# Re-planned step order of a raw-Bass attention and FFN layer: score products in bursts of three, most first-half F1 steps moved among them, V evacuation moved to the vector engine, and restacking DMAs shared between the sync and scalar queues

A Trainium2 kernel in raw Bass, reviewed for correctness before it was run.

## The reference

~~~python
import numpy as np
import jax
import jax.numpy as jnp
def _softmax(x, axis=-1):
    return jax.nn.softmax(x, axis=axis)
def _gelu(x):
    return jax.nn.gelu(x, approximate=True)
def _silu(x):
    return jax.nn.silu(x)
def _sigmoid(x):
    return jax.nn.sigmoid(x)
def _layernorm(x, axis=-1, eps=1e-05):
    m = jnp.mean(x, axis=axis, keepdims=True)
    v = jnp.var(x, axis=axis, keepdims=True)
    return (x - m) / jnp.sqrt(v + eps)
def _scatter_add(tgt, idx, src, axis=0):
    return tgt.at[idx].add(src)
def _segment_sum(src, seg, n):
    return jax.ops.segment_sum(src, seg, n)
kernel_name = 'mk_recurrent_d1_jaxref_r8_d03f1b'
def setup_inputs(seed: int=0):
    np.random.seed(seed)
    _w = jnp.asarray
    def _L0_attn_setup():
        import jax, jax.numpy as jnp
        import numpy as np
        B, SQ, H = (2, 256, 256)
        NH = 16
        HN = H // NH
        key = jax.random.key(seed)
        ks = jax.random.split(key, 6)
        query = jax.random.normal(ks[0], (B, SQ, H), dtype=jnp.float32)
        k_in = jax.random.normal(ks[1], (B, SQ, H), dtype=jnp.float32)
        v_in = jax.random.normal(ks[2], (B, SQ, H), dtype=jnp.float32)
        Wqkv = jax.random.normal(ks[3], (3 * H, H), dtype=jnp.float32) * (1.0 / np.sqrt(H))
        Wproj = jax.random.normal(ks[4], (H, H), dtype=jnp.float32) * (1.0 / np.sqrt(H))
        bproj = jnp.zeros((H,), dtype=jnp.float32)
        return {'query': query, 'key': k_in, 'value': v_in, 'Wqkv': Wqkv, 'Wproj': Wproj, 'bproj': bproj}
    _L0_attn_in = _L0_attn_setup()
    def _L0_ffn_setup():
        import jax, jax.numpy as jnp
        import numpy as np
        L, N, E, H, K = (256, 8, 256, 1024, 8)
        key = jax.random.key(seed)
        ks = jax.random.split(key, 6)
        return {'x': jax.random.normal(ks[0], (L, N, E), dtype=jnp.float32), 'proj1': jax.random.normal(ks[1], (H, E), dtype=jnp.float32) * 0.02, 'proj1_bias': jax.random.normal(ks[2], (H,), dtype=jnp.float32) * 0.02, 'proj2': jax.random.normal(ks[3], (E, H), dtype=jnp.float32) * 0.02, 'proj2_bias': jax.random.normal(ks[4], (E,), dtype=jnp.float32) * 0.02, 'gate_w': jax.random.normal(ks[5], (E, K), dtype=jnp.float32)}
    _L0_ffn_in = _L0_ffn_setup()
    _d = {'L0_attn_query': _L0_attn_in['query'], 'L0_attn_key': _L0_attn_in['key'], 'L0_attn_value': _L0_attn_in['value'], 'L0_attn_Wqkv': _L0_attn_in['Wqkv'], 'L0_attn_Wproj': _L0_attn_in['Wproj'], 'L0_attn_bproj': _L0_attn_in['bproj'], 'L0_ffn_proj1': _L0_ffn_in['proj1'], 'L0_ffn_proj1_bias': _L0_ffn_in['proj1_bias'], 'L0_ffn_proj2': _L0_ffn_in['proj2'], 'L0_ffn_proj2_bias': _L0_ffn_in['proj2_bias'], 'L0_ffn_gate_w': _L0_ffn_in['gate_w']}
    _x0 = _d['L0_attn_query']
    _d['L0_attn_query'] = jax.random.normal(jax.random.fold_in(jax.random.key(seed), 1), (4, 256, 256), dtype=_x0.dtype)
    del _x0
    return _d
def reference(L0_attn_query, L0_attn_key, L0_attn_value, L0_attn_Wqkv, L0_attn_Wproj, L0_attn_bproj, L0_ffn_proj1, L0_ffn_proj1_bias, L0_ffn_proj2, L0_ffn_proj2_bias, L0_ffn_gate_w):
    def _L0_attn_ref(query, key, value, Wqkv, Wproj, bproj):
        import jax, jax.numpy as jnp
        import numpy as np
        B, SQ, H = (2, 256, 256)
        NH = 16
        HN = H // NH
        b, sq, h = query.shape
        nh, hn = (NH, HN)
        norm = 1.0 / jnp.sqrt(jnp.asarray(hn, query.dtype))
        x = jnp.transpose(query, (1, 0, 2)).reshape(sq * b, h)
        mixed = x @ Wqkv.T
        mixed = mixed.reshape(sq, b, nh, 3, hn)
        q = mixed[..., 0, :]
        k = mixed[..., 1, :]
        v = mixed[..., 2, :]
        q = q.reshape(sq, b * nh, hn).transpose(1, 0, 2)
        k = k.reshape(sq, b * nh, hn).transpose(1, 0, 2)
        v = v.reshape(sq, b * nh, hn).transpose(1, 0, 2)
        attn = jnp.einsum('gqd,gkd->gqk', q, k) * norm
        attn = jax.nn.softmax(attn, axis=-1)
        ctx = jnp.einsum('gqk,gkd->gqd', attn, v)
        ctx = ctx.reshape(nh, b, sq, hn)
        ctx = jnp.transpose(ctx, (2, 1, 0, 3)).reshape(sq * b, h)
        out = ctx @ Wproj.T + bproj
        out = out.reshape(sq, b, h)
        return jnp.transpose(out, (1, 0, 2))
    def _L0_ffn_ref(x, proj1, proj1_bias, proj2, proj2_bias, gate_w):
        import jax, jax.numpy as jnp
        import numpy as np
        L, N, E, H, K = (256, 8, 256, 1024, 8)
        dst = jnp.argmax(jnp.einsum('lne,ek->lnk', x, gate_w), axis=-1)
        h = jax.nn.gelu(jnp.einsum('lne,he->lnh', x, proj1) + proj1_bias, approximate=False)
        out = jnp.einsum('lnh,eh->lne', h, proj2) + proj2_bias
        del dst
        return out
    x = L0_attn_query
    xn = _layernorm(x, axis=-1)
    s = _L0_attn_ref(xn, L0_attn_key, L0_attn_value, L0_attn_Wqkv, L0_attn_Wproj, L0_attn_bproj)
    g = _silu(_L0_ffn_ref(xn, L0_ffn_proj1, L0_ffn_proj1_bias, L0_ffn_proj2, L0_ffn_proj2_bias, L0_ffn_gate_w))
    x = x + s * g
    return x
_drawn_inputs = setup_inputs
def setup_inputs(seed=0):
    import zlib
    import numpy as np
    out = dict(_drawn_inputs(seed))
    spreads = {'L0_attn_bproj': (0.0, 2.0)}
    factors = {'L0_attn_Wqkv': 6.253,
     'L0_attn_Wproj': 6.218,
     'L0_ffn_proj1': 5.661,
     'L0_ffn_proj1_bias': 8.0,
     'L0_ffn_proj2': 4.859,
     'L0_ffn_proj2_bias': 8.0}
    for name, (base, spread) in spreads.items():
        noise = np.random.default_rng([zlib.crc32(name.encode()), seed]).standard_normal(out[name].shape)
        drawn = base * np.exp(spread * noise) if base else spread * noise
        out[name] = jnp.asarray(drawn.astype(out[name].dtype))
    for name, factor in factors.items():
        out[name] = (out[name] * factor).astype(out[name].dtype)
    return out
~~~

## The kernel before

This version passed the check below.

~~~python
import concourse.bass as bass
from concourse import mybir
from contextlib import ExitStack
B, SQ, E = 4, 256, 256
NH, HN = 16, 16
F = 1024
P = 128
TOK = B * SQ
TT = TOK // P
HALF = TOK // 2
KC = E // P
FC = F // P
EPS = 1e-5
SCALE = HN ** -0.5
HP = NH // 2
GROUPS = B * 4
STK = 48
STM = STK + 2
WARM = 5
AHEAD = 6
VW = HN + 1
PAIRS = [(j, b) for half in range(2) for j in range(HP // 2) for b in (2 * half, 2 * half + 1)]
def build_order():
    order = [("XT", 0), ("XT", 1)] + [("QK", 0, i) for i in range(4)]
    order += [("XT", 2), ("XT", 3)] + [("QK", 1, i) for i in range(4)]
    order += [("V", 0, p) for p in range(2)]
    order += [("F1", n) for n in range(FC)]
    order += [("V", 1, p) for p in range(2)]
    ffn = [("F2", u, part) for u in range(TT) for part in range(4)]
    filler = [(s, 1) for s in ffn[:4 * TT // 2]] + [(("F1", n), 1.9) for n in range(FC, 2 * FC)]
    filler += [(s, 1) for s in ffn[4 * TT // 2:4 * TT // 2 + AHEAD]]
    ffn = ffn[4 * TT // 2 + AHEAD:]
    share = sum(w for _, w in filler) / len(PAIRS)
    at = 0
    for n in range(len(PAIRS)):
        while filler and at < (n + 1) * share - 0.5:
            step, w = filler.pop(0)
            order.append(step)
            at += w
        order += [("S", 2 * n), ("S", 2 * n + 1)]
        if n and PAIRS[n - 1][1] == B - 1:
            order.append(("MT", PAIRS[n - 1][0]))
    assert not filler
    for g in range(GROUPS):
        j, b = divmod(g, B)
        order += [("ST", 2 * g), ("ST", 2 * g + 1)]
        if g >= 1:
            order.append(("PV", g - 1))
        if ffn and (b <= 1 or len(ffn) > 2 * (HP // 2 - 1 - j)):
            order.append(ffn.pop(0))
        if g == 1:
            order.append(("MT", HP // 2 - 1))
        if b == 3:
            order.append(("TURN", 0, j))
        if b == 1 and j >= 1:
            order.append(("TURN", 1, j - 1))
        if b >= 2 and j >= 1:
            u = 2 * (j - 1) + b - 2
            order += [("PJ", u, 0), ("PJ", u, 1)]
        if g == GROUPS - 1:
            order.append(("GATE",))
    assert not ffn
    return order + [("PJ", 6, 0), ("PJ", 7, 0), ("PV", GROUPS - 1), ("TURN", 1, 3), ("PJ", 6, 1), ("PJ", 7, 1)]
def layer_kernel(nc, x, wqkv, w1, b1, w2, b2, wp, bp, out):
    f32, f32r = mybir.dt.float32, mybir.dt.float32r
    ALU, ACT, AX = mybir.AluOpType, mybir.ActivationFunctionType, mybir.AxisListType
    order = build_order()
    def steps(*kinds):
        return [s for s in order if s[0] in kinds]
    ctx = ExitStack()
    with ctx:
        def sem(name):
            return ctx.enter_context(nc.semaphore(name))
        slab = 53184
        arena = ctx.enter_context(nc.sbuf_tensor("arena", [P, slab], f32))
        base = nc.sbuf_base - slab * 4
        used = [0]
        def at(name, shape, dtype, where=None):
            size = 4
            for n in shape[1:]:
                size *= n
            if where is None:
                where = used[0]
                used[0] += (size + 31) // 32 * 32
                assert used[0] <= slab * 4, (name, used[0])
            return nc.alloc_sbuf_tensor_at(name, shape, dtype, offset=base + where)
        KB = 1024
        hT_at = used[0]
        hTh = at("hTh", [P, FC, HALF], f32r)
        hTl_at = used[0]
        hTl = at("hTl", [P, FC, HALF], f32r)
        hG = at("hG", [P, FC, HALF], f32, hTl_at)
        xs = at("xs", [P, TT, E], f32, hT_at)
        stage_at = used[0]
        stage = at("stage", [P, 2, 4, 2, HALF], f32r)
        PT = at("PT", [P, 4, 2, 2, SQ], f32, stage_at)
        ctxn = at("ctxn", [P, KC, SQ], f32, stage_at + 16 * KB)
        ctxT = at("ctxT", [P, KC, SQ], f32, stage_at + 18 * KB)
        wph = at("wph", [P, KC, E], f32r, stage_at + 20 * KB)
        wpl = at("wpl", [P, KC, E], f32r, stage_at + 22 * KB)
        cTh = at("cTh", [P, 2, KC, SQ], f32r, stage_at + 24 * KB)
        cTl = at("cTl", [P, 2, KC, SQ], f32r, stage_at + 28 * KB)
        qs = at("qs", [P, HP, TOK], f32r)
        ks = at("ks", [P, HP, TOK], f32r)
        xTh_at = used[0]
        xTh = at("xTh", [P, KC, TOK], f32r)
        xTl_at = used[0]
        xTl = at("xTl", [P, KC, TOK], f32r)
        xb = at("xb", [P, TT, E], f32, xTh_at)
        fin = at("fin", [P, 4, E], f32, xTl_at)
        bg = at("bg", [P, 2, E], f32, xTl_at + 4 * KB)
        w1h = at("w1h", [P, KC, F], f32r)
        w1l_at = used[0]
        w1l = at("w1l", [P, KC, F], f32r)
        w1_raw = at("w1_raw", [P, KC, F], f32, w1l_at)
        w2h = at("w2h", [P, FC, E], f32r)
        w2l_at = used[0]
        w2l = at("w2l", [P, FC, E], f32r)
        w2_raw = at("w2_raw", [P, FC, E], f32, w2l_at)
        wps = at("wps", [P, KC, E], f32)
        wq_at = used[0]
        wqh = at("wqh", [P, 3, KC, E], f32r)
        wql_at = used[0]
        wql = at("wql", [P, 3, KC, E], f32r)
        wqkv_raw = at("wqkv_raw", [P, 3, KC, E], f32, wql_at)
        gate = at("gate", [P, TT, E], f32, wq_at)
        yh = at("yh", [P, 2, E], f32, wq_at + 8 * KB)
        th = at("th", [P, 2, E], f32, wq_at + 10 * KB)
        VA = at("VA", [P, TT, NH, VW], f32)
        ident = at("ident", [P, P], f32)
        ones = at("ones", [2, SQ], f32)
        warm = at("warm", [P, HALF // 2], f32, stage_at)
        cd = at("cd", [P, 2, SQ], f32)
        b1s = at("b1s", [P, FC], f32)
        b2s = at("b2s", [P, E], f32)
        bps = at("bps", [P, E], f32)
        stats = at("stats", [P, TT, 6], f32)
        mv = at("mv", [P, TT, 2], f32)
        veps = at("veps", [P, TT], f32)
        mhalf = at("mhalf", [P, TT], f32)
        rstd = at("rstd", [P, TT], f32)
        negm = at("negm", [P, HP // 2, 2, 2, 2, B], f32)
        mm = at("mm", [2 * HP * 2, 2, 2, P], f32r)
        rc = at("rc", [P, 2, SQ // 32], f32)
        bank = ctx.enter_context(nc.psum_tensor("bank", [P, 8, HALF], f32))
        x_in = [sem(f"x_in{b}") for b in range(B)]
        wqkv_in = [sem(f"wqkv_in{c}") for c in range(3)]
        w1_in, w2_in, wp_in, bias_in = (sem(n) for n in ("w1_in", "w2_in", "wp_in", "bias_in"))
        x_again = sem("x_again")
        stored = [sem(f"stored{u}") for u in range(TT)]
        ident_set, ident_ready, ones_ready, va_ones, mhalf_set = (
            sem(n) for n in ("ident_set", "ident_ready", "ones_ready", "va_ones", "mhalf_set"))
        wqkv_hi, wqkv_lo, w1_hi, w1_lo, w2_hi, w2_lo = (
            sem(n) for n in ("wqkv_hi", "wqkv_lo", "w1_hi", "w1_lo", "w2_hi", "w2_lo"))
        stats_done, mv_done, veps_done, rstd_done, xn_done = (
            sem(n) for n in ("stats_done", "mv_done", "veps_done", "rstd_done", "xn_done"))
        xt_made, xt_hi, xt_lo = sem("xt_made"), sem("xt_hi"), sem("xt_lo")
        qk_made, qk_hi, qk_lo = sem("qk_made"), sem("qk_hi"), sem("qk_lo")
        v_made, v_out, f1_made, gelu_done = sem("v_made"), sem("v_out"), sem("f1_made"), sem("gelu_done")
        h_hi, h_lo, warm_set = sem("h_hi"), sem("h_lo"), sem("warm_set")
        stacked = [sem(f"stacked{h}") for h in range(2)]
        ones_rows = sem("ones_rows")
        s_made, max_done, st_made, exp_done = sem("s_made"), sem("max_done"), sem("st_made"), sem("exp_done")
        mt_made, m_hi, m_lo = sem("mt_made"), sem("m_hi"), sem("m_lo")
        m_rows = [sem(f"m_rows{j}") for j in range(HP // 2)]
        pv_made, cd_out, rc_done, norm_done = (sem(n) for n in ("pv_made", "cd_out", "rc_done", "norm_done"))
        turned, ct_hi, ct_lo, wp_hi, wp_lo = (sem(n) for n in ("turned", "ct_hi", "ct_lo", "wp_hi", "wp_lo"))
        f2_made, b2_half, yh_done, th_done, gate_done, bg_done, xb_done = (
            sem(n) for n in ("f2_made", "b2_half", "yh_done", "th_done", "gate_done", "bg_done", "xb_done"))
        pj_made, gated, fin_done = sem("pj_made"), sem("gated"), sem("fin_done")
        first_s = order.index(("S", 0))
        ring = ("QK", "V", "F1", "MT")
        def banks():
            home, free, taken, turn, count = {}, {}, {}, 0, {}
            for n, s in enumerate(order):
                kind = s[0]
                if kind in ("GATE", "TURN") or (kind == "F2" and s[2] > 0) or (kind == "PJ" and s[2] > 0):
                    continue
                count[kind] = count.get(kind, 0) + 1
                if kind == "XT":
                    home[s] = (2 * (s[1] % 2), 2 * (s[1] % 2) + 1)
                elif kind in ("S", "ST"):
                    slot = s[1] % (3 if kind == "S" else 2)
                    home[s] = (2 * slot, 2 * slot + 1)
                elif kind == "PV":
                    home[s] = (4 + s[1] % 2,)
                elif (kind in ring and s != ("MT", HP // 2 - 1)) or (kind == "F2" and s[1] < TT // 2):
                    home[s] = (5 + turn % 3,) if n < first_s else (6 + turn % 2,)
                    turn += 1
                elif kind == "F2" or s[:2] == ("PJ", TT - 1):
                    home[s] = (6,)
                else:
                    home[s] = (7,)
                free[s] = list(dict.fromkeys(taken[k] for k in home[s] if k in taken))
                done = {"XT": xt_lo, "QK": qk_lo, "V": v_out, "F1": gelu_done, "F2": yh_done, "MT": m_lo, "S": max_done,
                        "ST": exp_done, "PV": cd_out, "PJ": gated}[kind]
                for k in home[s]:
                    taken[k] = (done, count[kind] * (KC if kind == "XT" else 1))
            return home, free
        home, free = banks()
        def bank_of(*s):
            return bank[:, home[s][0], :]
        def scores_of(*s):
            return bank[:, home[s][0]:home[s][0] + 2, :].rearrange("p a (q c) -> p a q c", q=2)
        block = ctx.enter_context(nc.Block())
        @block.sync
        def _(sp):
            x_t = x.rearrange("(b p t) e -> p b (t e)", p=P, t=2)
            out_t = out.rearrange("(b p t) e -> p b t e", p=P, t=2)
            for b in range(2):
                sp.dma_start(xs[:, 2 * b:2 * b + 2, :], x_t[:, b, :]).then_inc(x_in[b], 16)
            for c in range(3):
                sp.dma_start(wqkv_raw[:, c], wqkv[c]).then_inc(wqkv_in[c], 16)
            for b in range(2, B):
                sp.dma_start(xs[:, 2 * b:2 * b + 2, :], x_t[:, b, :]).then_inc(x_in[b], 16)
            sp.dma_start(w1_raw[:], w1).then_inc(w1_in, 16)
            sp.dma_start(w2_raw[:], w2).then_inc(w2_in, 16)
            for m in range(4):
                for odd in range(2):
                    row, src = 32 * m + HN * odd, 4 * HN * odd + HN * m
                    sp.dma_start(wps[row:row + HN], wp[src:src + HN]).then_inc(wp_in, 16)
            sp.wait_ge(ones_ready, 1)
            for par in range(2):
                sp.dma_start(ks[64 * par + STK:64 * par + STM, :, :].bitcast(f32)
                             .rearrange("p h (b t) -> p (h b) t", t=SQ),
                             ones[0:2, None, :].to_broadcast([2, HP * B, SQ])).then_inc(ones_rows, 16)
            for h in range(2):
                cols = slice(h * HALF, (h + 1) * HALF)
                for i in range(4):
                    stack, parts = (qs, (0, 0, 1)) if i < 2 else (ks, (0, 1, 0))
                    sp.wait_ge(qk_hi, 4 * h + i + 1)
                    sp.wait_ge(qk_lo, 4 * h + i + 1)
                    for n, part in enumerate(parts):
                        row = 64 * (i % 2) + n
                        sp.dma_start(stack[row:row + STK:3, :, cols].bitcast(f32),
                                     stage[:, h, i, part, :].bitcast(f32)).then_inc(stacked[h], 16)
            for j in range(HP // 2):
                if j == 2:
                    sp.wait_ge(f1_made, 2 * FC)
                    sp.dma_start(xb[:].rearrange("p (b t) e -> p b (t e)", t=2), x_t).then_inc(x_again, 16)
                sp.wait_ge(m_hi, j + 1)
                sp.wait_ge(m_lo, j + 1)
                for qt in range(2):
                    for part in range(2):
                        rows = qs[STK + part:P:64, 2 * j:2 * j + 2, :].rearrange("a h (b q t) -> a (h b) q t", q=2, t=P)
                        sp.dma_start(rows[:, :, qt, :].bitcast(f32),
                                     mm[qt * NH:(qt + 1) * NH, j % 2, part, :].bitcast(f32)).then_inc(m_rows[j], 16)
            for u in range(TT):
                sp.wait_ge(fin_done, u + 1)
                sp.dma_start(out_t[:, u // 2, u % 2, :],
                             fin[:, u % 4, :]).then_inc(stored[u], 16)
            for u in range(TT):
                sp.wait_ge(stored[u], 16)
        @block.gpsimd
        def _(pool):
            nc.gpsimd.memset(mhalf[:], -0.5).then_inc(mhalf_set, 1)
            nc.gpsimd.memset(ident[:], 0.0).then_inc(ident_set, 1)
            pool.wait_ge(ident_set, 1)
            nc.gpsimd.affine_select(out=ident[:], in_=ident[:], compare_op=ALU.not_equal, fill=1.0, base=0,
                                    pattern=[[-1, P]], channel_multiplier=1).then_inc(ident_ready, 1)
            nc.gpsimd.memset(ones[:], 1.0).then_inc(ones_ready, 1)
            nc.gpsimd.memset(VA[:, :, :, HN:VW], 1.0).then_inc(va_ones, 1)
            def rsqrt(b):
                pool.wait_ge(veps_done, b + 1)
                nc.gpsimd.tensor_tensor(rstd[:, 2 * b:2 * b + 2], veps[:, 2 * b:2 * b + 2],
                                        mhalf[:, 2 * b:2 * b + 2], ALU.pow).then_inc(rstd_done, 1)
            pool.wait_ge(mhalf_set, 1)
            rsqrt(0)
            rsqrt(1)
            for c in range(3):
                pool.wait_ge(wqkv_hi, c + 1)
                nc.gpsimd.tensor_tensor(wql[:, c], wqkv_raw[:, c], wqh[:, c].bitcast(f32),
                                        ALU.subtract).then_inc(wqkv_lo, 1)
            rsqrt(2)
            rsqrt(3)
            for kc in range(KC):
                pool.wait_ge(w1_hi, kc + 1)
                nc.gpsimd.tensor_tensor(w1l[:, kc, :], w1_raw[:, kc, :], w1h[:, kc, :].bitcast(f32),
                                        ALU.subtract).then_inc(w1_lo, 1)
            for q in range(2):
                pool.wait_ge(w2_hi, q + 1)
                fs = slice(4 * q, 4 * q + 4)
                nc.gpsimd.tensor_tensor(w2l[:, fs, :], w2_raw[:, fs, :], w2h[:, fs, :].bitcast(f32),
                                        ALU.subtract).then_inc(w2_lo, 1)
            for n in range(2 * FC):
                pool.wait_ge(h_hi, n + 1)
                nc.gpsimd.tensor_tensor(hTl[:, n % FC, :], hG[:, n % FC, :], hTh[:, n % FC, :].bitcast(f32),
                                        ALU.subtract).then_inc(h_lo, 1)
            pool.wait_ge(wp_hi, 1)
            nc.gpsimd.tensor_tensor(wpl[:], wps[:], wph[:].bitcast(f32), ALU.subtract).then_inc(wp_lo, 1)
            pool.wait_ge(x_again, 16)
            pool.wait_ge(bias_in, 48)
            for u in range(TT):
                pool.wait_ge(gate_done, u + 1)
                if u >= 2:
                    pool.wait_ge(xb_done, u - 1)
                nc.gpsimd.tensor_tensor(bg[:, u % 2, :], gate[:, u, :], bps[:], ALU.mult).then_inc(bg_done, 1)
                pool.wait_ge(bg_done, u + 1)
                nc.gpsimd.tensor_tensor(xb[:, u, :], xb[:, u, :], bg[:, u % 2, :], ALU.add).then_inc(xb_done, 1)
        @block.scalar
        def _(act):
            act.dma_start(b1s[:], b1).then_inc(bias_in, 16)
            act.dma_start(b2s[:], b2.to_broadcast([P, E])).then_inc(bias_in, 16)
            act.dma_start(bps[:], bp.to_broadcast([P, E])).then_inc(bias_in, 16)
            act.wait_ge(warm_set, 1)
            nc.scalar.activation(rc[0:1, 0, 0:1], warm[0:1, 0:1], ACT.Gelu)
            def split_wqkv(c):
                act.wait_ge(wqkv_in[c], 16)
                nc.scalar.activation(wqh[:, c], wqkv_raw[:, c], ACT.Copy).then_inc(wqkv_hi, 1)
            split_wqkv(0)
            split_wqkv(1)
            n_qk = n_v = n_f1 = n_mt = 0
            for s in order:
                if s[0] == "XT":
                    b = s[1]
                    act.wait_ge(xt_made, b + 1)
                    for kc in range(KC):
                        nc.scalar.activation(xTh[:, kc, b * SQ:(b + 1) * SQ], bank[:, home[("XT", b)][kc], 0:SQ],
                                             ACT.Copy).then_inc(xt_hi, 1)
                    if b == 0:
                        split_wqkv(2)
                elif s[0] == "QK":
                    h, i = s[1:]
                    act.wait_ge(qk_made, n_qk + 1)
                    nc.scalar.activation(stage[:, h, i, 0, :], bank_of(*s), ACT.Copy,
                                         scale=SCALE if i < 2 else 1.0).then_inc(qk_hi, 1)
                    n_qk += 1
                    if n_qk in (5, 6):
                        act.wait_ge(w1_in, 16)
                        kc = n_qk - 5
                        nc.scalar.activation(w1h[:, kc, :], w1_raw[:, kc, :], ACT.Copy).then_inc(w1_hi, 1)
                    if n_qk == 8:
                        act.wait_ge(w2_in, 16)
                        for q in range(2):
                            fs = slice(4 * q, 4 * q + 4)
                            nc.scalar.activation(w2h[:, fs, :], w2_raw[:, fs, :], ACT.Copy).then_inc(w2_hi, 1)
                elif s[0] == "V":
                    h, p = s[1:]
                    act.wait_ge(v_made, n_v + 1)
                    tt = 4 * h + 2 * p
                    nc.scalar.activation(VA[:, tt:tt + 2, :, 0:HN],
                                         bank_of(*s).rearrange("p (t n d) -> p t n d", t=2, d=HN),
                                         ACT.Copy).then_inc(v_out, 1)
                    n_v += 1
                elif s[0] == "F1":
                    f = s[1] % FC
                    if n_f1 == 0:
                        act.wait_ge(bias_in, 48)
                        act.wait_ge(xt_made, B)
                    if n_f1 == FC:
                        act.wait_ge(f2_made, TT // 2)
                    act.wait_ge(f1_made, n_f1 + 1)
                    nc.scalar.activation(hG[:, f, :], bank_of(*s), ACT.Gelu,
                                         bias=b1s[:, f:f + 1]).then_inc(gelu_done, 1)
                    n_f1 += 1
                    act.wait_ge(gelu_done, n_f1)
                    nc.scalar.activation(hTh[:, f, :], hG[:, f, :], ACT.Copy).then_inc(h_hi, 1)
                elif s[0] == "MT":
                    if s[1] >= 2:
                        act.wait_ge(m_rows[s[1] - 2], 64)
                    act.wait_ge(mt_made, n_mt + 1)
                    nc.scalar.activation(mm[:, s[1] % 2, 0, :], bank_of(*s)[0:2 * HP * 2, 0:P], ACT.Copy).then_inc(m_hi, 1)
                    n_mt += 1
                elif s[0] == "ST":
                    w = s[1]
                    act.wait_ge(st_made, w + 1)
                    if w < 4:
                        act.wait_ge(stacked[0], 192)
                    if w >= 4:
                        act.wait_ge(pv_made, (w - 4) // 2 + 1)
                    nc.scalar.activation(PT[:, w % 4], scores_of(*s), ACT.Exp).then_inc(exp_done, 1)
                    if w == 4:
                        act.wait_ge(wp_in, 128)
                        act.wait_ge(stacked[1], 192)
                        nc.scalar.activation(wph[:], wps[:], ACT.Copy).then_inc(wp_hi, 1)
                elif s[0] == "F2" and s[2] == 3:
                    u = s[1]
                    act.wait_ge(yh_done, u + 1)
                    if u >= 2:
                        act.wait_ge(gate_done, u - 1)
                    nc.scalar.activation(th[:, u % 2, :], yh[:, u % 2, :], ACT.Tanh).then_inc(th_done, 1)
                elif s[0] == "TURN":
                    kc, j = s[1:]
                    act.wait_ge(turned, KC * j + kc + 1)
                    if j >= 2:
                        act.wait_ge(pj_made, 2 * (j - 1))
                    nc.scalar.activation(cTh[:, j % 2, kc, :], ctxT[:, kc, :], ACT.Copy).then_inc(ct_hi, 1)
        @block.vector
        def _(dve):
            def norm_stats(b):
                dve.wait_ge(x_in[b], 16)
                for t in (2 * b, 2 * b + 1):
                    nc.vector.bn_stats(stats[:, t, :], xs[:, t, :]).then_inc(stats_done, 1)
                for t in (2 * b, 2 * b + 1):
                    dve.wait_ge(stats_done, t + 1)
                    nc.vector.bn_aggr(mv[:, t, :], stats[:, t, :]).then_inc(mv_done, 1)
                dve.wait_ge(mv_done, 2 * b + 2)
                nc.vector.tensor_scalar_add(veps[:, 2 * b:2 * b + 2], mv[:, 2 * b:2 * b + 2, 1],
                                            EPS).then_inc(veps_done, 1)
            def norm_apply(b):
                dve.wait_ge(rstd_done, b + 1)
                for t in (2 * b, 2 * b + 1):
                    nc.vector.tensor_scalar(xs[:, t, :], xs[:, t, :], mv[:, t, 0:1], rstd[:, t:t + 1],
                                            ALU.subtract, ALU.mult).then_inc(xn_done, 1)
            def finish_gate(u):
                dve.wait_ge(yh_done, u + 1)
                dve.wait_ge(th_done, u + 1)
                nc.vector.scalar_tensor_tensor(gate[:, u, :], th[:, u % 2, :], 1.0, yh[:, u % 2, :],
                                               ALU.add, ALU.mult).then_inc(gate_done, 1)
            nc.vector.memset(warm[:], 0.0).then_inc(warm_set, 1)
            norm_stats(0)
            norm_stats(1)
            norm_apply(0)
            norm_apply(1)
            n_qk = n_mt = 0
            for s in order:
                if s[0] == "XT":
                    b = s[1]
                    cols = slice(b * SQ, (b + 1) * SQ)
                    for kc in range(KC):
                        dve.wait_ge(xt_hi, KC * b + kc + 1)
                        nc.vector.tensor_tensor(xTl[:, kc, cols], bank[:, home[("XT", b)][kc], 0:SQ],
                                                xTh[:, kc, cols].bitcast(f32), ALU.subtract).then_inc(xt_lo, 1)
                    if b == 1:
                        norm_stats(2)
                        norm_stats(3)
                elif s[0] == "QK":
                    h, i = s[1:]
                    dve.wait_ge(qk_hi, n_qk + 1)
                    nc.vector.scalar_tensor_tensor(stage[:, h, i, 1, :], bank_of(*s),
                                                   SCALE if i < 2 else 1.0, stage[:, h, i, 0, :].bitcast(f32),
                                                   ALU.mult, ALU.subtract).then_inc(qk_lo, 1)
                    n_qk += 1
                    if n_qk <= 2:
                        norm_apply(n_qk + 1)
                elif s[0] == "S":
                    j, b = PAIRS[s[1] // 2]
                    dve.wait_ge(s_made, s[1] + 1)
                    nc.vector.tensor_reduce(negm[:, j, :, :, s[1] % 2, b].rearrange("p q a -> p a q"), scores_of(*s),
                                            axis=AX.X, op=ALU.max, negate=True).then_inc(max_done, 1)
                elif s[0] == "MT":
                    dve.wait_ge(m_hi, n_mt + 1)
                    nc.vector.tensor_tensor(mm[:, s[1] % 2, 1, :], bank_of(*s)[0:2 * HP * 2, 0:P],
                                            mm[:, s[1] % 2, 0, :].bitcast(f32), ALU.subtract).then_inc(m_lo, 1)
                    n_mt += 1
                elif s[0] == "PV":
                    g = s[1]
                    j, b = divmod(g, B)
                    kc, odd = divmod(b, 2)
                    dve.wait_ge(pv_made, g + 1)
                    if g == 0:
                        dve.wait_ge(stacked[1], 192)
                    if g >= 2:
                        dve.wait_ge(norm_done, g - 1)
                    nc.vector.transpose(cd[:, g % 2, :], bank_of(*s)[:, 0:SQ]).then_inc(cd_out, 1)
                    tv = cd[:, g % 2, :].rearrange("p (c r) -> p c r", r=32)
                    dve.wait_ge(cd_out, g + 1)
                    nc.vector.reciprocal(rc[:, g % 2], tv[:, :, HN]).then_inc(rc_done, 1)
                    dve.wait_ge(rc_done, g + 1)
                    if j >= 1:
                        dve.wait_ge(turned, KC * (j - 1) + kc + 1)
                    nc.vector.tensor_tensor(
                        ctxn[:, kc, :].rearrange("p (c r) -> p c r", r=32)[:, :, HN * odd:HN * (odd + 1)],
                        tv[:, :, 0:HN], rc[:, g % 2, :, None].to_broadcast([P, SQ // 32, HN]),
                        ALU.mult).then_inc(norm_done, 1)
                    if odd:
                        dve.wait_ge(norm_done, g + 1)
                        if j >= 1:
                            dve.wait_ge(ct_lo, KC * (j - 1) + kc + 1)
                        nc.vector.transpose(ctxT[:, kc, :], ctxn[:, kc, :]).then_inc(turned, 1)
                elif s[0] == "F2" and s[2] == 3:
                    u = s[1]
                    if u == 0:
                        dve.wait_ge(bias_in, 48)
                        nc.vector.tensor_scalar(b2s[:], b2s[:], 0.5, None, ALU.mult).then_inc(b2_half, 1)
                        dve.wait_ge(b2_half, 1)
                        dve.wait_ge(v_made, 4)
                    dve.wait_ge(f2_made, u + 1)
                    if u >= 2:
                        dve.wait_ge(gate_done, u - 1)
                    nc.vector.scalar_tensor_tensor(yh[:, u % 2, :], bank_of("F2", u, 0)[:, 0:E], 0.5, b2s[:],
                                                   ALU.mult, ALU.add).then_inc(yh_done, 1)
                    if u >= 1:
                        finish_gate(u - 1)
                elif s[0] == "GATE":
                    finish_gate(TT - 1)
                elif s[0] == "TURN":
                    kc, j = s[1:]
                    dve.wait_ge(ct_hi, KC * j + kc + 1)
                    nc.vector.tensor_tensor(cTl[:, j % 2, kc, :], ctxT[:, kc, :],
                                            cTh[:, j % 2, kc, :].bitcast(f32), ALU.subtract).then_inc(ct_lo, 1)
                elif s[0] == "PJ" and s[2] == KC - 1:
                    u = s[1]
                    dve.wait_ge(pj_made, u + 1)
                    dve.wait_ge(xb_done, u + 1)
                    if u >= 4:
                        dve.wait_ge(stored[u - 4], 16)
                    dst = fin[:, u % 4, :]
                    nc.vector.tensor_tensor(dst, bank_of("PJ", u, 0)[:, 0:E], gate[:, u, :], ALU.mult).then_inc(gated, 1)
                    dve.wait_ge(gated, u + 1)
                    nc.vector.tensor_tensor(dst, dst, xb[:, u, :], ALU.add).then_inc(fin_done, 1)
        @block.tensor
        def _(pe):
            def product(dst, lhs, rhs, chunks, first=True, last=True, rhs_hi=None, lhs_lo=None, rhs_lo=None,
                        passes=((0, 0), (1, 0), (0, 1))):
                todo = [(kc, a, b) for a, b in passes for kc in chunks]
                for n, (kc, a, b) in enumerate(todo):
                    if rhs_hi and (a, b) == (0, 0):
                        pe.wait_ge(rhs_hi[0], rhs_hi[1] + n + 1)
                    if rhs_lo and (a, b) == (0, 1):
                        pe.wait_ge(rhs_lo[0], rhs_lo[1] + n - 2 * len(chunks) + 1)
                    if lhs_lo and (a, b, kc) == (1, 0, chunks[0]):
                        pe.wait_ge(*lhs_lo)
                    m = nc.tensor.matmul(dst, lhs(kc, a), rhs(kc, b), start=first and n == 0,
                                         stop=last and n == len(todo) - 1)
                return m
            def wait_free(s):
                for done, value in free[s]:
                    pe.wait_ge(done, value)
            def warm_up():
                for _ in range(WARM):
                    nc.tensor.matmul(bank[:, 7, 0:HALF // 2], warm[:, 0:P], warm[:], start=True, stop=True)
            pe.wait_ge(warm_set, 1)
            warm_up()
            pe.wait_ge(ident_ready, 1)
            for s in order:
                if s[0] == "XT":
                    b = s[1]
                    wait_free(s)
                    for t in range(2):
                        pe.wait_ge(xn_done, 2 * b + t + 1)
                        for kc in range(KC):
                            last = nc.tensor.transpose(bank[:, home[("XT", b)][kc], 0:SQ][:, t * P:(t + 1) * P],
                                                       xs[:, 2 * b + t, kc * P:(kc + 1) * P], ident[:])
                    last.then_inc(xt_made, 1)
                elif s[0] == "QK":
                    h, i = s[1:]
                    pe.wait_ge(wqkv_hi, i // 2 + 1)
                    wait_free(s)
                    cuts = [(0, SQ), (1, SQ)] if (h, i) == (0, 0) else [(h, HALF)]
                    for n, width in cuts:
                        cols = slice(n * width, (n + 1) * width)
                        seen = KC * (cols.stop // SQ - 1)
                        last = product(bank_of(*s)[:, n * width % HALF:n * width % HALF + width],
                                       lambda kc, a: (wqh, wql)[a][:, i // 2, kc, (i % 2) * P:(i % 2 + 1) * P],
                                       lambda kc, a: (xTh, xTl)[a][:, kc, cols], range(KC),
                                       rhs_hi=(xt_hi, seen), lhs_lo=(wqkv_lo, i // 2 + 1), rhs_lo=(xt_lo, seen))
                    last.then_inc(qk_made, 1)
                elif s[0] == "V":
                    h, p = s[1:]
                    pe.wait_ge(wqkv_lo, 3)
                    wait_free(s)
                    for t in range(2):
                        c = (4 * h + 2 * p + t) * P
                        last = product(bank_of(*s)[:, t * E:(t + 1) * E],
                                       lambda kc, a: (xTh, xTl)[a][:, kc, c:c + P],
                                       lambda kc, a: (wqh, wql)[a][:, 2, kc, :], range(KC))
                    last.then_inc(v_made, 1)
                elif s[0] == "F1":
                    h, f = divmod(s[1], FC)
                    pe.wait_ge(w1_hi, 2)
                    wait_free(s)
                    product(bank_of(*s),
                            lambda kc, a: (w1h, w1l)[a][:, kc, f * P:(f + 1) * P],
                            lambda kc, a: (xTh, xTl)[a][:, kc, h * HALF:(h + 1) * HALF], range(KC),
                            lhs_lo=(w1_lo, 2)).then_inc(f1_made, 1)
                elif s[0] == "S":
                    j, b = PAIRS[s[1] // 2]
                    hp = 2 * j + s[1] % 2
                    if s[1] in (0, B * HP // 2):
                        pe.wait_ge(stacked[b // 2], 192)
                    wait_free(s)
                    for qt in range(2):
                        for par in range(2):
                            rows = slice(64 * par, 64 * par + STK)
                            c = b * SQ + qt * P
                            last = nc.tensor.matmul(scores_of(*s)[:, par, qt, :], qs[rows, hp, c:c + P],
                                                    ks[rows, hp, b * SQ:(b + 1) * SQ], start=True, stop=True)
                    last.then_inc(s_made, 1)
                elif s[0] == "MT":
                    j = s[1]
                    pe.wait_ge(max_done, 2 * (PAIRS.index((j, B - 1)) + 1))
                    wait_free(s)
                    nc.tensor.transpose(bank_of(*s)[0:2 * HP * 2, 0:P], negm[:, j].rearrange("p q a h b -> p (q a h b)"),
                                        ident[:]).then_inc(mt_made, 1)
                elif s[0] == "ST":
                    j, b = divmod(s[1] // 2, B)
                    hp = 2 * j + s[1] % 2
                    if b == 0 and s[1] % 2 == 0:
                        pe.wait_ge(m_rows[j], 64)
                        pe.wait_ge(ones_rows, 32)
                    wait_free(s)
                    for kt in range(2):
                        for par in range(2):
                            rows = slice(64 * par, 64 * par + STM)
                            c = b * SQ + kt * P
                            last = nc.tensor.matmul(scores_of(*s)[:, par, kt, :], ks[rows, hp, c:c + P],
                                                    qs[rows, hp, b * SQ:(b + 1) * SQ], start=True, stop=True)
                    last.then_inc(st_made, 1)
                elif s[0] == "F2":
                    u, part = s[1:]
                    fs = range(2 * part, 2 * part + 2)
                    c = (u % 4) * P
                    pe.wait_ge(h_lo, FC * (u // 4) + fs[-1] + 1)
                    if part == 0:
                        pe.wait_ge(w2_lo, 2)
                        wait_free(s)
                    m = product(bank_of("F2", u, 0)[:, 0:E],
                                lambda fc, a: (hTh, hTl)[a][:, fc, c:c + P],
                                lambda fc, a: (w2h, w2l)[a][:, fc, :], fs, first=part == 0, last=part == 3)
                    if part == 3:
                        m.then_inc(f2_made, 1)
                elif s[0] == "PV":
                    g = s[1]
                    j, b = divmod(g, B)
                    pe.wait_ge(exp_done, 2 * g + 2)
                    if g == 0:
                        pe.wait_ge(v_out, 4)
                        pe.wait_ge(va_ones, 1)
                        pe.wait_ge(gelu_done, 2 * FC)
                    wait_free(s)
                    for kt in range(2):
                        for m in range(4):
                            w = 2 * g + m // 2
                            last = nc.tensor.matmul(bank_of(*s)[32 * m:32 * m + VW, 0:SQ], VA[:, 2 * b + kt, 4 * j + m, :],
                                                    PT[:, w % 4, m % 2, kt, :], start=(kt == 0), stop=(kt == 1))
                    last.then_inc(pv_made, 1)
                elif s[0] == "PJ":
                    u, kc = s[1:]
                    j, qt = divmod(u, 2)
                    pe.wait_ge(ct_hi, KC * j + kc + 1)
                    if u == 0:
                        pe.wait_ge(wp_lo, 1)
                    if kc == 0:
                        wait_free(s)
                    last = product(bank_of("PJ", u, 0)[:, 0:E],
                                   lambda k, a: (cTh, cTl)[a][:, j % 2, k, qt * P:(qt + 1) * P],
                                   lambda k, a: (wph, wpl)[a][:, k, :], range(kc, kc + 1),
                                   first=kc == 0, last=kc == KC - 1, lhs_lo=(ct_lo, KC * j + kc + 1),
                                   passes=((0, 0), (0, 1), (1, 0)))
                    if kc == KC - 1:
                        last.then_inc(pj_made, 1)
def kernel(**inputs):
    import numpy as np
    import concourse.bacc as bacc
    from concourse.bass_utils import run_bass_kernel_spmd
    a = {n: np.asarray(v) for n, v in inputs.items()}
    x = a["L0_attn_query"].reshape(TOK, E)
    w = a["L0_attn_Wqkv"].reshape(2, 2, 4, 3, HN, E)
    qk = w[:, :, :, 0:2].transpose(3, 1, 4, 2, 0, 5).reshape(2 * E, E)
    v = w[:, :, :, 2].transpose(2, 0, 1, 3, 4).reshape(E, E)
    def chunks(wt):
        return np.ascontiguousarray(wt.reshape(-1, P, wt.shape[1]).transpose(1, 0, 2))
    arrays = {
        "x": x,
        "wqkv": np.stack([chunks(c.T) for c in (qk[:E], qk[E:], v)]),
        "w1": chunks(a["L0_ffn_proj1"].T),
        "b1": np.ascontiguousarray(a["L0_ffn_proj1_bias"].reshape(FC, P).T),
        "w2": chunks(a["L0_ffn_proj2"].T),
        "b2": a["L0_ffn_proj2_bias"].reshape(1, E),
        "wp": chunks(a["L0_attn_Wproj"].T),
        "bp": a["L0_attn_bproj"].reshape(1, E),
    }
    nc = bacc.Bacc("TRN2", target_bir_lowering=False, num_devices=1)
    f32 = mybir.dt.float32
    args = [nc.dram_tensor(n, v.shape, f32, kind="ExternalInput").ap() for n, v in arrays.items()]
    out = nc.dram_tensor("out", (TOK, E), f32, kind="ExternalOutput").ap()
    layer_kernel(nc, *args, out)
    r = run_bass_kernel_spmd(nc, [arrays], core_ids=[0])
    return r.results[0]["out"].reshape(B, SQ, E)
~~~

## The change

The change aims to start the attention score products sooner and to give each engine longer stretches of work. Only two F1 steps now run before the first score product. The rest become filler between bursts of three S steps, and MT transposes 0 to 2 each come one burst after the maxima they need. The V copies move from the scalar to the vector engine, and half of the Q/K restacking DMAs are issued from the scalar queue so that they start earlier.

~~~diff
--- before.py
+++ after.py
@@ -17,31 +17,32 @@
 STK = 48
 STM = STK + 2
 WARM = 5
 AHEAD = 6
+BURST = 3
+LEAD = 2
 VW = HN + 1
 PAIRS = [(j, b) for half in range(2) for j in range(HP // 2) for b in (2 * half, 2 * half + 1)]
 def build_order():
     order = [("XT", 0), ("XT", 1)] + [("QK", 0, i) for i in range(4)]
     order += [("XT", 2), ("XT", 3)] + [("QK", 1, i) for i in range(4)]
-    order += [("V", 0, p) for p in range(2)]
-    order += [("F1", n) for n in range(FC)]
-    order += [("V", 1, p) for p in range(2)]
+    order += [("V", h, p) for h in range(2) for p in range(2)]
+    order += [("F1", n) for n in range(LEAD)]
     ffn = [("F2", u, part) for u in range(TT) for part in range(4)]
-    filler = [(s, 1) for s in ffn[:4 * TT // 2]] + [(("F1", n), 1.9) for n in range(FC, 2 * FC)]
-    filler += [(s, 1) for s in ffn[4 * TT // 2:4 * TT // 2 + AHEAD]]
-    ffn = ffn[4 * TT // 2 + AHEAD:]
-    share = sum(w for _, w in filler) / len(PAIRS)
-    at = 0
-    for n in range(len(PAIRS)):
+    filler = [(("F1", n), 1.9) for n in range(LEAD, FC)] + [(s, 1) for s in ffn[:2 * TT]]
+    filler += [(("F1", n), 1.9) for n in range(FC, 2 * FC)] + [(s, 1) for s in ffn[2 * TT:2 * TT + AHEAD]]
+    ffn = ffn[2 * TT + AHEAD:]
+    bursts = [range(n, min(n + BURST, 2 * len(PAIRS))) for n in range(0, 2 * len(PAIRS), BURST)]
+    share = sum(w for _, w in filler) / len(bursts)
+    at, turn = 0, []
+    for n, burst in enumerate(bursts):
+        order += [("MT", j) for j in turn] + [("S", u) for u in burst]
+        turn = [PAIRS[u // 2][0] for u in burst if u % 2 and PAIRS[u // 2][1] == B - 1]
         while filler and at < (n + 1) * share - 0.5:
             step, w = filler.pop(0)
             order.append(step)
             at += w
-        order += [("S", 2 * n), ("S", 2 * n + 1)]
-        if n and PAIRS[n - 1][1] == B - 1:
-            order.append(("MT", PAIRS[n - 1][0]))
-    assert not filler
+    assert turn == [HP // 2 - 1] and not filler
     for g in range(GROUPS):
         j, b = divmod(g, B)
         order += [("ST", 2 * g), ("ST", 2 * g + 1)]
         if g >= 1:
@@ -201,8 +202,17 @@
         def bank_of(*s):
             return bank[:, home[s][0], :]
         def scores_of(*s):
             return bank[:, home[s][0]:home[s][0] + 2, :].rearrange("p a (q c) -> p a q c", q=2)
+        def restack(queue, h, i):
+            cols = slice(h * HALF, (h + 1) * HALF)
+            stack, parts = (qs, (0, 0, 1)) if i < 2 else (ks, (0, 1, 0))
+            queue.wait_ge(qk_hi, 4 * h + i + 1)
+            queue.wait_ge(qk_lo, 4 * h + i + 1)
+            for n, part in enumerate(parts):
+                row = 64 * (i % 2) + n
+                queue.dma_start(stack[row:row + STK:3, :, cols].bitcast(f32),
+                                stage[:, h, i, part, :].bitcast(f32)).then_inc(stacked[h], 16)
         block = ctx.enter_context(nc.Block())
         @block.sync
         def _(sp):
             x_t = x.rearrange("(b p t) e -> p b (t e)", p=P, t=2)
@@ -224,17 +234,10 @@
                 sp.dma_start(ks[64 * par + STK:64 * par + STM, :, :].bitcast(f32)
                              .rearrange("p h (b t) -> p (h b) t", t=SQ),
                              ones[0:2, None, :].to_broadcast([2, HP * B, SQ])).then_inc(ones_rows, 16)
             for h in range(2):
-                cols = slice(h * HALF, (h + 1) * HALF)
-                for i in range(4):
-                    stack, parts = (qs, (0, 0, 1)) if i < 2 else (ks, (0, 1, 0))
-                    sp.wait_ge(qk_hi, 4 * h + i + 1)
-                    sp.wait_ge(qk_lo, 4 * h + i + 1)
-                    for n, part in enumerate(parts):
-                        row = 64 * (i % 2) + n
-                        sp.dma_start(stack[row:row + STK:3, :, cols].bitcast(f32),
-                                     stage[:, h, i, part, :].bitcast(f32)).then_inc(stacked[h], 16)
+                for i in (0, 2):
+                    restack(sp, h, i)
             for j in range(HP // 2):
                 if j == 2:
                     sp.wait_ge(f1_made, 2 * FC)
                     sp.dma_start(xb[:].rearrange("p (b t) e -> p b (t e)", t=2), x_t).then_inc(x_again, 16)
@@ -308,9 +311,9 @@
                 act.wait_ge(wqkv_in[c], 16)
                 nc.scalar.activation(wqh[:, c], wqkv_raw[:, c], ACT.Copy).then_inc(wqkv_hi, 1)
             split_wqkv(0)
             split_wqkv(1)
-            n_qk = n_v = n_f1 = n_mt = 0
+            n_qk = n_f1 = n_mt = 0
             for s in order:
                 if s[0] == "XT":
                     b = s[1]
                     act.wait_ge(xt_made, b + 1)
@@ -318,14 +321,18 @@
                         nc.scalar.activation(xTh[:, kc, b * SQ:(b + 1) * SQ], bank[:, home[("XT", b)][kc], 0:SQ],
                                              ACT.Copy).then_inc(xt_hi, 1)
                     if b == 0:
                         split_wqkv(2)
+                    if b == 2:
+                        restack(act, 0, 3)
                 elif s[0] == "QK":
                     h, i = s[1:]
                     act.wait_ge(qk_made, n_qk + 1)
                     nc.scalar.activation(stage[:, h, i, 0, :], bank_of(*s), ACT.Copy,
                                          scale=SCALE if i < 2 else 1.0).then_inc(qk_hi, 1)
                     n_qk += 1
+                    if i == 2:
+                        restack(act, h, 1)
                     if n_qk in (5, 6):
                         act.wait_ge(w1_in, 16)
                         kc = n_qk - 5
                         nc.scalar.activation(w1h[:, kc, :], w1_raw[:, kc, :], ACT.Copy).then_inc(w1_hi, 1)
@@ -333,19 +340,12 @@
                         act.wait_ge(w2_in, 16)
                         for q in range(2):
                             fs = slice(4 * q, 4 * q + 4)
                             nc.scalar.activation(w2h[:, fs, :], w2_raw[:, fs, :], ACT.Copy).then_inc(w2_hi, 1)
-                elif s[0] == "V":
-                    h, p = s[1:]
-                    act.wait_ge(v_made, n_v + 1)
-                    tt = 4 * h + 2 * p
-                    nc.scalar.activation(VA[:, tt:tt + 2, :, 0:HN],
-                                         bank_of(*s).rearrange("p (t n d) -> p t n d", t=2, d=HN),
-                                         ACT.Copy).then_inc(v_out, 1)
-                    n_v += 1
                 elif s[0] == "F1":
                     f = s[1] % FC
                     if n_f1 == 0:
+                        restack(act, 1, 3)
                         act.wait_ge(bias_in, 48)
                         act.wait_ge(xt_made, B)
                     if n_f1 == FC:
                         act.wait_ge(f2_made, TT // 2)
@@ -411,9 +411,9 @@
             norm_stats(0)
             norm_stats(1)
             norm_apply(0)
             norm_apply(1)
-            n_qk = n_mt = 0
+            n_qk = n_mt = n_v = 0
             for s in order:
                 if s[0] == "XT":
                     b = s[1]
                     cols = slice(b * SQ, (b + 1) * SQ)
@@ -432,8 +432,15 @@
                                                    ALU.mult, ALU.subtract).then_inc(qk_lo, 1)
                     n_qk += 1
                     if n_qk <= 2:
                         norm_apply(n_qk + 1)
+                elif s[0] == "V":
+                    h, p = s[1:]
+                    n_v += 1
+                    dve.wait_ge(v_made, n_v)
+                    tt = 4 * h + 2 * p
+                    nc.vector.tensor_copy(VA[:, tt:tt + 2, :, 0:HN],
+                                          bank_of(*s).rearrange("p (t n d) -> p t n d", t=2, d=HN)).then_inc(v_out, 1)
                 elif s[0] == "S":
                     j, b = PAIRS[s[1] // 2]
                     dve.wait_ge(s_made, s[1] + 1)
                     nc.vector.tensor_reduce(negm[:, j, :, :, s[1] % 2, b].rearrange("p q a -> p a q"), scores_of(*s),
~~~

## The check

The check is the build for the chip, then a run in the instruction-level simulator with its race detector on. The run must end, and the outputs must be finite and agree with the reference within bounds. The ways it can end:

A. it passes
B. a data race: two accesses to the same memory (SBUF, PSUM or DRAM) that nothing orders, a PSUM bank conflict among them
C. a semaphore race: a wait that different increments can meet, or an increment or clear that is not ordered with a wait and can change what the wait sees
D. deadlock or hang: instructions wait on each other for ever, whether the build finds the cycle, the simulator stops, or the run times out
E. NaN or inf turns up in an output or on the way
F. wrong values: finite, but they differ from the reference by more than the check allows
G. a read of memory that was never written or still holds another tile's data, or an access out of bounds
H. the build refuses the kernel: no space, an operand or instruction that the hardware rules do not allow, or a check of the builder such as low-precision accumulation
I. the chip stops the program with an error

## The review, before the run

**Restacking DMAs.** `restack` issues three DMAs per (h, i). Sync takes i = 0 and 2, and scalar takes 1 and 3. Each `stacked[h]` therefore still totals 12 × 16 = 192, and every wait asks for exactly 192, so two issuing queues cannot satisfy it early. Each call waits on `qk_hi` and `qk_lo` for its own stage slice. The scalar calls come after the matching activations: (h,1) at QK i==2, (0,3) at XT 2, (1,3) at the first F1. The vector work they wait for needs only earlier scalar work, so there is no cycle here. Later overlays of `stage` (PT, ctxn, wph) still wait for 192.

**V on the vector engine.** `dve.wait_ge(v_made, n_v)` runs over 1 to 4, and `v_out` rises in the same order. PV waits for `v_out` 4, and bank reuse waits on `v_out`. Shapes are [128,2,16,16] on both sides, and the ones column is disjoint. Safe.

**F1 and F2 overlays.** F1(0) still waits `xt_made` ≥ 4 before hTh overwrites xs. F1(8) still waits `f2_made` ≥ 4. `yh` and `gate` over wqh and wql still wait `v_made` 4. Safe.

**S banks.** S(2) takes banks 4 and 5, and bank 5 last held F1(0), so it waits `gelu_done` 1. Slots rotate by three on `max_done`. Safe.

**Build asserts.** The maxima for MT 0 to 3 complete at S 19, 23, 27 and 31, in bursts 6, 7, 9 and 10. The final `turn` is [3]. The filler weighs 11.4 + 16 + 15.2 + 6 = 48.6 over 11 bursts, a share of 4.418, and it runs out in the last burst. Both asserts hold.

**Banks 6 and 7, the least trusted place.** Steps in `ring` and F2 with u < 4 alternate by `6 + turn % 2`, but F2 with u ≥ 4 is pinned by `home[s] = (6,)` and does not advance `turn`. An F2 group holds its bank across four parts, and other steps may now fall between the parts.

- Burst 8 ends with F1(14), at weight 40.7.
- Burst 9 is S 27, 28, 29 with limit 10 × 4.418 − 0.5 = 43.68. It appends F1(15) (42.6), F2(4,0) (43.6) and, because 43.6 < 43.68, F2(4,1) (44.6). It stops there.
- S 27 is PAIRS[13] = (2,3), so `turn` = [2] and burst 10 opens with MT(2).
- The order is F2(4,0), F2(4,1), **MT(2)**, S 30, S 31, F2(4,2), F2(4,3).

The ring steps before MT(2) are 8 QK, 4 V, 16 F1, 4 F2 and 2 MT, which is 34. That is even, so MT(2) goes to bank 6, which the open F2(4) group holds. `taken[6]` is `(yh_done, 5)`, because F2(4) is the fifth F2 counted.

At MT(2) the tensor engine executes `wait_free(s)`, which is `pe.wait_ge(yh_done, 5)`. The vector engine makes the fifth `yh_done` only at F2(4,3), after `dve.wait_ge(f2_made, u + 1)` with u = 4. The fifth `f2_made` comes from F2(4,3) on the tensor engine, which its program places after MT(2). The tensor engine waits for itself.

The other engines then stall. Vector waits on `m_hi` 3, scalar on `mt_made` 3, and sync on `m_hi` 3 for j = 2. Nothing else increments `yh_done`.

The old order escaped this. MT(2) had the same turn number 34 and the same bank 6, but its filler had reached weight 35.2 by then, so F2(4,3) was already issued. MT(0) (bank 6 after F1(8)) and MT(1) (bank 7 after F1(10)) remain fine, since a complete F1 was the last holder.

No race was found on the path leading to this point. Numerics are unchanged.

A 2%, B 2%, C 1%, D 92%, E 0%, F 1%, G 1%, H 1%, I 0%.

Forecast: D

## The result

The version deadlocked.

~~~text
DeadlockException: Deadlock detected!
simulate(): machine quiescent with 45 timeline(s) still parked — deadlock:
  core 0 I-155: parked on SemWait { wait: SyncWait { sync_type: semaphore, id: 157, ant_name: Some("m_hi"), wait_mode: sem_ge_imm, wait_value: Some(3), wait_reg: None }, receive_overhead_ns: 0 }
  core 0 I-1644: parked on DeviceAcquire { device: Engine { engine: PE, component: WAIT_STAGE }, role: OTHER, parts: DeviceParts { mask: 65535, mode: 0 } }
  core 0 I-1644: parked on SemWait { wait: SyncWait { sync_type: semaphore, id: 174, ant_name: Some("yh_done"), wait_mode: sem_ge_imm, wait_value: Some(5), wait_reg: None }, receive_overhead_ns: 29 }
  core 0 I-1646: parked on DeviceAcquire { device: Engine { engine: PE, component: WAIT_STAGE }, role: OTHER, parts: DeviceParts { mask: 65535, mode: 0 } }
  core 0 I-1647: parked on DeviceAcquire { device: Engine { engine: PE, component: WAIT_STAGE }, role: OTHER, parts: DeviceParts { mask: 65535, mode: 0 } }
  core 0 I-1648: parked on DeviceAcquire { device: Engine { engine: PE, component: WAIT_STAGE }, role: OTHER, parts: DeviceParts { mask: 65535, mode: 0 } }
  core 0 I-1649: parked on DeviceAcquire { device: Engine { engine: PE, component: WAIT_STAGE }, role: OTHER, parts: DeviceParts { mask: 65535, mode: 0 } }
  core 0 I-1651: parked on DeviceAcquire { device: Engine { engine: PE, component: WAIT_STAGE }, role: OTHER, parts: DeviceParts { mask: 65535, mode: 0 } }
  core 0 I-1652: parked on DeviceAcquire { device: Engine { engine: PE, component: WAIT_STAGE }, role: OTHER, parts: DeviceParts { mask: 65535, mode: 0 } }
  core 0 I-1653: parked on DeviceAcquire { device: Engine { engine: PE, component: WAIT_STAGE }, role: OTHER, parts: DeviceParts { mask: 65535, mode: 0 } }
  core 0 I-1663: parked on DeviceAcquire { device: Engine { engine: PE, component: WAIT_STAGE }, role: OTHER, parts: DeviceParts { mask: 65535, mode: 0 
~~~

## The repair

A later version passed the same check. Against the failing version:

~~~diff
--- before.py
+++ after.py
@@ -169,7 +169,7 @@
         f2_made, b2_half, yh_done, th_done, gate_done, bg_done, xb_done = (
             sem(n) for n in ("f2_made", "b2_half", "yh_done", "th_done", "gate_done", "bg_done", "xb_done"))
         pj_made, gated, fin_done = sem("pj_made"), sem("gated"), sem("fin_done")
-        first_s = order.index(("S", 0))
+        first_s, late = order.index(("S", 0)), order.index(("F2", TT // 2, 0))
         ring = ("QK", "V", "F1", "MT")
         def banks():
             home, free, taken, turn, count = {}, {}, {}, 0, {}
@@ -185,7 +185,7 @@
                     home[s] = (2 * slot, 2 * slot + 1)
                 elif kind == "PV":
                     home[s] = (4 + s[1] % 2,)
-                elif (kind in ring and s != ("MT", HP // 2 - 1)) or (kind == "F2" and s[1] < TT // 2):
+                elif (kind in ring and not (kind == "MT" and n > late)) or (kind == "F2" and s[1] < TT // 2):
                     home[s] = (5 + turn % 3,) if n < first_s else (6 + turn % 2,)
                     turn += 1
                 elif kind == "F2" or s[:2] == ("PJ", TT - 1):
~~~

## Which parts matter

Each of these was run through the same check:

- only the part of the repair at lines 172 to 172 (from `first_s = order.index(("S", 0))`) of the failing version: deadlocked, as before

## Why

**Two lines allocate bank 6 by different rules.** Ring steps and early F2 groups alternate by `home[s] = (5 + turn % 3,) if n < first_s else (6 + turn % 2,)`. F2 groups with u ≥ 4 go to `home[s] = (6,)` and leave `turn` alone. An F2 group keeps its bank open over four parts, and only its part 0 calls `wait_free`. The allocator therefore assumes that no other step for that bank lies between part 0 and part 3. The new `build_order` breaks this.

**The order.**
- `filler` weighs 48.6 over 11 bursts, so `share` is about 4.418.
- Before burst 9 `at` is 40.7, and the limit there is 43.68. The burst appends F1(15) at 42.6, F2(4,0) at 43.6 and F2(4,1) at 44.6, then stops.
- Burst 9 holds S 27, and PAIRS[13] is (2,3), so burst 10 opens with `[("MT", j) for j in turn]`, which is MT(2). S 30, S 31, F2(4,2) and F2(4,3) come after it.

**The bank.** Before MT(2) the ring has placed 8 QK, 4 V, 16 F1, 4 F2 and 2 MT, 34 in all. 34 is even, so MT(2) gets bank 6. F2(4) has just taken that bank, with `taken[6]` equal to `(yh_done, 5)`.

**The cycle, in tensor-engine program order:** F2(4,0), F2(4,1), MT(2), F2(4,2), F2(4,3). The holder of bank 6 is F2(4), opened before MT(2) and closed after it. The waiter is MT(2). It waits for the fifth `yh_done`, which the vector engine makes only after the fifth `f2_made`, and that increment belongs to F2(4,3). The tensor engine waits for its own later work.

This is the `yh_done` wait of value 5 on I-1644, an instruction that also appears against engine PE. MT(2) is the only tensor-engine step whose free list holds that pair. The `m_hi` wait of 3 follows from it: sync and vector both wait for the third `m_hi`, and scalar cannot make it without `mt_made` 3. The tool text does not say which of the two I-155 is.

The version before gave MT(2) the same bank, but there F2(4,3) preceded it.

**The repair.** The cure is the changed condition `not (kind == "MT" and n > late)`. Any MT after F2(4,0) now falls through to bank 7. The last holder of bank 7 before MT(2) is F1(15), turn number 33, so MT(2) waits for `gelu_done` 16, from a step already issued. MT(3) also comes after `late` and goes to bank 7 as before.

The line that defines `late` has no effect alone, and the run with only that line deadlocked as before. The changed condition alone was not run, and it would lack the name `late`.

This is a cure, not silence. The wait was right: dropping it would let the transpose write columns 0:P of bank 6 over an unfinished F2 sum (not run).

**Not settled.** The tool text is cut off, so the other parked instructions cannot all be named. Other values of `BURST`, `LEAD` or `AHEAD` were not run.

## On a chip

Yes: the tensor engine would hold a semaphore wait that only its own later matmul can lead to, so the kernel would hang there too. This rests on the code's program order and on the Trainium skill's "Debugging Trainium Hangs", which lists unsatisfiable semaphore waits as a cause of kernel hangs; no chip run is shown.

## The review in hindsight

The review was right in both letter and cause. Two counts decided it. The weight arithmetic showed burst 9 appending F2(4,1) because "43.6 < 43.68" and stopping there, which leaves the F2(4) group open across the burst boundary. The turn count of 34 showed MT(2) landing in the bank that group holds. From these it named the exact wait, `pe.wait_ge(yh_done, 5)`, and the stalls on `m_hi` 3, and the tool printed both values.

Comparing with the old order also mattered. MT(2) had the same bank there, so the allocator text alone looked proven; the review recounted the old filler and found F2(4,3) already issued.

One phrase is loose: "other steps may now fall between the parts" suggests that this is new. S steps fell between F2 parts before as well. What is new is a step for the same bank falling there.

## What to carry to other kernels

When a change reorders steps on one in-order engine, list again every accumulation group that spans several steps, and check that no step between its first and last part is assigned the same PSUM bank. A bank allocator that passed under one order may depend on that order, especially when some users rotate and others are pinned. For each wait on a free bank, find the increment it needs and confirm that every step of the waiting engine that leads to it, directly or through other engines, comes earlier in that engine's program.
